# A change to a kernel

A Trainium2 kernel in raw Bass. Each change is traced through the code before it is run; then its result is given, and at the end why.

## The inputs

The reference program's inputs, by name, type and shape:

~~~text
L0_attn_y_all: float32 [2, 2048, 256]
L0_attn_Wq: float32 [256, 256]
L0_attn_bq: float32 [256]
L0_attn_Wk: float32 [256, 256]
L0_attn_bk: float32 [256]
L0_attn_Wv: float32 [256, 256]
L0_attn_bv: float32 [256]
L0_attn_Wo: float32 [256, 256]
L0_attn_bo: float32 [256]
L0_ffn_W_r: float32 [256, 256]
L0_ffn_W_k: float32 [256, 256]
L0_ffn_W_v: float32 [256, 256]
L0_ffn_mu_r: float32 [256]
L0_ffn_mu_k: float32 [256]
~~~

## The kernel

This version passes the check below. Parts that the changes do not touch are left out, as marked.

~~~python
import concourse.bass as bass
from concourse import mybir
from contextlib import ExitStack
def attention_channel_mix_block(nc, y, wq, bq, wk, bk, wv, bv, wo, bo, w_r, w_k, w_v, mu_r, mu_k, out):
    f32, f32r, bf16 = mybir.dt.float32, mybir.dt.float32r, mybir.dt.bfloat16
    ALU, ACT = mybir.AluOpType, mybir.ActivationFunctionType
    B, T, C = y.shape
    P = 128
    KC = C // P
    TG = 4
    GW = TG * P
    GB = T // GW
    NG = B * GB
    NX = 4
    NT = 2
    SCALE = float(C) ** -0.5
    MASKED = 1.0e30
# ... lines 18 to 24 stand in the diff
        return 0 <= s < NS and STEPS[s][1] == STEPS[s][0] % GB
    def width(s):
        return (STEPS[s][2] + 1) * P if diagonal(s) else GW
# ... lines 28 to 51 stand in the diff
                out_ += [("apply", G, t) for t in range(TG) if s == at[0] - 2 + t // 2]
        return out_
    SLOTS = range(-2, END)
    STAGES = {s: stages(s) for s in SLOTS}
    ON_PE = ("xT", "kT", "v", "e", "hT", "kk", "rr", "ff")
    USES = [("xT", 0, 0), ("xT", 0, 1), ("kT", 0, 0), ("kT", 0, 1), ("e", 0, 0), ("v", 0, 0), ("v", 0, 1)]
    USES += [u for s in SLOTS for u in STAGES[s] if u[0] in ON_PE]
# ... lines 59 to 61 left out
    with ctx:
        def sb(name, shape, dt=f32):
            return ctx.enter_context(nc.sbuf_tensor(name, shape, dt))
        def sem(name):
            return ctx.enter_context(nc.semaphore(name))
        x_in = sb("x_in", [P, NX, TG, C])
        xhat = sb("xhat", [P, TG, C])
        o_sum = sb("o_sum", [P, TG, C])
        h_row = sb("h_row", [P, TG, C])
        gate = sb("gate", [P, TG, C])
        xT_hi, xT_lo = sb("xT_hi", [P, NT, KC, GW], f32r), sb("xT_lo", [P, NT, KC, GW], f32r)
        kT_hi, kT_lo = sb("kT_hi", [P, KC, T], f32r), sb("kT_lo", [P, KC, T], f32r)
        v_hi, v_lo = sb("v_hi", [P, T // P, C], f32r), sb("v_lo", [P, T // P, C], f32r)
        e_row = sb("e_row", [P, T])
        prob = sb("prob", [P, 2, GW])
        pT_hi, pT_lo = sb("pT_hi", [P, 2, GW], f32r), sb("pT_lo", [P, 2, GW], f32r)
        hT = sb("hT", [P, KC, GW + 1])
        mix = sb("mix", [P, 2 * KC, GW])
        mix_hi, mix_lo = sb("mix_hi", [P, 2 * KC, GW], f32r), sb("mix_lo", [P, 2 * KC, GW], f32r)
        act_hi, act_lo = sb("act_hi", [P, KC, GW], f32r), sb("act_lo", [P, KC, GW], f32r)
# ... lines 82 to 93 stand in the diff
        minus_half = sb("minus_half", [P, TG])
        stats = sb("stats", [P, TG, 6])
        mean_var = sb("mean_var", [P, TG, 2])
        var_eps = sb("var_eps", [P, TG])
        rstd = sb("rstd", [P, TG])
        stats2 = sb("stats2", [P, TG, 6])
        mean_var2 = sb("mean_var2", [P, TG, 2])
# ... lines 101 to 109 stand in the diff
        raw_ffn = mix[:, 0:3, :].rearrange("p m (k c) -> p m k c", k=KC)
        wkT, wqT = [prob[:, i, :].rearrange("p (k c) -> p k c", k=KC) for i in range(2)]
        wvT = hT[:, 0, 0:GW].rearrange("p (k c) -> p k c", k=KC)
        bo_rows = gate[:, 0, :]
        mask_f = gate[:, 1, 0:P]
        bank_s, bank_p, bank_o, bank_g = [
            [ctx.enter_context(nc.psum_tensor(f"{n}{i}", [P, GW], f32)) for i in range(2)] for n in ("S", "PT", "O", "G")]
        ffn_bank = (bank_p[0], bank_p[1], bank_o[0])
# ... lines 118 to 133 stand in the diff
            "squared act_high act_split r_ready gate_ready ff_ready ff_used out_ready").split()]
        block = ctx.enter_context(nc.Block())
        def halves(w):
            return w.rearrange("(k p) c -> p k c", p=P)
        @block.sync
# ... lines 139 to 150 stand in the diff
            for G in range(2, NX):
                load(G)
            for G in range(NG):
                for i in range(2):
                    sp.wait_ge(out_ready, 2 * G + i + 1)
                    if i == 1 and G + NX < NG:
                        load(G + NX)
                    t = G * TG + 2 * i
                    sp.dma_start(out_t[:, t:t + 2, :], gate[:, 2 * i:2 * i + 2, :]).then_inc(stored, 16)
            sp.wait_ge(stored, 32 * NG)
        @block.gpsimd
        def _(pool):
            g = nc.gpsimd
            g.memset(ident[:], 0.0).then_inc(const_ready, 1)
            g.memset(minus_half[:], -0.5).then_inc(const_ready, 1)
            g.memset(mask_f, 0.0).then_inc(const_ready, 1)
            pool.wait_ge(const_ready, 3)
            g.affine_select(out=ident[:], in_=ident[:], compare_op=ALU.not_equal, fill=1.0, base=0,
                            pattern=[[-1, P]], channel_multiplier=1).then_inc(const_ready, 1)
            g.affine_select(out=mask_f, in_=mask_f, compare_op=ALU.is_ge, fill=MASKED, base=0,
                            pattern=[[-1, P]], channel_multiplier=1).then_inc(const_ready, 1)
# ... lines 172 to 174 left out
            def rsqrt(mv, ve, rs, ready, eps_done, done, count, tiles):
                pool.wait_ge(ready, count)
                g.tensor_scalar(ve[:, tiles], mv[:, tiles, 1], EPS, None, ALU.add).then_inc(eps_done, 1)
                pool.wait_ge(eps_done, count)
                g.tensor_tensor(rs[:, tiles], ve[:, tiles], minus_half[:, tiles], ALU.pow).then_inc(done, 1)
            def rsqrt1(G):
                rsqrt(mean_var, var_eps, rstd, var1_ready, eps1_ready, rstd1_ready, G + 1, slice(0, TG))
            def rsqrt2(G, p):
                rsqrt(mean_var2, var_eps2, rstd2, var2_ready, eps2_ready, rstd2_ready, TG * G + p + 1, slice(p, p + 1))
            def add_bias(G, i):
                pool.wait_ge(xhat_ready, TG * G + 2 * i + 2)
                if G == 0 and i == 0:
                    pool.wait_ge(bias_ready, 1)
# ... lines 188 to 203 stand in the diff
                add_bias(G, 0)
                add_bias(G, 1)
# ... lines 206 to 222 stand in the diff
            with nc.allow_non_contiguous_dma(reason="vectors of 256 numbers, once"):
                for i, vec in enumerate((bq, bk, bv, mu_r, mu_k)):
                    sc.dma_start(cols[:, i, :], vec.rearrange("(k p) -> p k", p=P)).then_inc(col_loaded, 16)
            for i, (dst, src) in enumerate(((wkT, bank_p[0]), (wqT, bank_p[1]), (wvT, bank_s[0]))):
                sc.wait_ge(fold_ready, i + 1)
                a.activation(dst, src[:].rearrange("p (k c) -> p k c", k=KC), ACT.Copy).then_inc(fold_moved, 1)
            def high(dst, src, done, **kw):
                a.activation(dst, src, ACT.Copy, **kw).then_inc(done, 1)
            def pairs(bank):
                return bank[:].rearrange("p (t c) -> p t c", c=C)
            def xT_part(G, h):
                sc.wait_ge(xT_ready, KC * G + h + 1)
                if G >= NT and h == 0:
                    sc.wait_ge(s_ready, FIRST[G - NT + 1])
                high(xT_hi[:, G % NT, h], bank_of("xT", G, h)[:], xT_high)
# ... lines 238 to 246 left out
            def v_part(G, i):
                sc.wait_ge(v_ready, 2 * G + i + 1)
                if G >= GB and i == 0:
                    sc.wait_ge(o_ready, chunk_free(G))
                t = (G % GB) * TG + 2 * i
                high(v_hi[:, t:t + 2, :], pairs(bank_of("v", G, i)), v_high)
            def e_part(G):
                sc.wait_ge(e_ready, G + 1)
                if G >= GB:
                    sc.wait_ge(s_used, chunk_free(G))
                g0 = (G % GB) * GW
                a.activation(e_row[:, g0:g0 + GW], bank_of("e", G, 0)[:], ACT.Identity, bias=e_const[:, 0:1]).then_inc(e_copied, 1)
            def exps(s):
# ... lines 260 to 309 stand in the diff
            for i in range(2):
                v_part(0, i)
            for i in range(3):
                sc.wait_ge(ffn_ready, i + 1)
                high(ffn_hi[:, i], pairs(ffn_bank[i]), ffn_high, scale=FFN_SCALE[i])
            for s in SLOTS:
                if 0 <= s + 1 < NS:
# ... lines 317 to 337 left out
        def _(dve):
            v = nc.vector
            def low(dst, src, hi, done):
                v.tensor_tensor(dst, src, hi.bitcast(f32), ALU.subtract).then_inc(done, 1)
            def ln1_stats(G, t):
                if t == 0:
                    dve.wait_ge(x_loaded[G % NX], 16 * (G // NX + 1))
                v.bn_stats(stats[:, t, :], x_in[:, G % NX, t, :]).then_inc(stat1, 1)
                if t == TG - 1:
                    dve.wait_ge(stat1, TG * (G + 1))
                    for u in range(TG):
                        last = v.bn_aggr(mean_var[:, u, :], stats[:, u, :])
                    last.then_inc(var1_ready, 1)
            def ln1_apply(G, t):
                if t == 0:
# ... lines 353 to 358 stand in the diff
                dve.wait_ge(xT_high, KC * G + h + 1)
                low(xT_lo[:, G % NT, h], bank_of("xT", G, h)[:], xT_hi[:, G % NT, h], xT_split)
            def kT_part(G, h):
                dve.wait_ge(kT_high, KC * G + h + 1)
                g0 = (G % GB) * GW
                v.scalar_tensor_tensor(kT_lo[:, h, g0:g0 + GW], bank_of("kT", G, h)[:], bkq[:, h:h + 1],
                                       kT_hi[:, h, g0:g0 + GW].bitcast(f32), ALU.add, ALU.subtract).then_inc(kT_split, 1)
            def v_part(G, i):
# ... lines 367 to 372 stand in the diff
                ln1_apply(0, t)
# ... lines 374 to 381 stand in the diff
            v.scalar_tensor_tensor(wkq_lo[:], bank_s[1][:].rearrange("p (k c) -> p k c", k=KC), -SCALE,
                                   wkq_hi[:].bitcast(f32), ALU.mult, ALU.subtract).then_inc(fold_split, 1)
# ... lines 384 to 398 stand in the diff
                v_part(0, i)
            for i in range(3):
                dve.wait_ge(ffn_high, i + 1)
                v.scalar_tensor_tensor(ffn_lo[:, i], ffn_bank[i][:].rearrange("p (k c) -> p k c", k=KC), FFN_SCALE[i],
                                       ffn_hi[:, i].bitcast(f32), ALU.mult, ALU.subtract).then_inc(ffn_split, 1)
            v.memset(hT[:, :, 0:1], 0.0).then_inc(prev_ready, 1)
            def scores(s):
                G, c, p = STEPS[s]
                w = width(s)
                if diagonal(s) and p == 0:
                    dve.wait_ge(e_copied, G + 1)
                dve.wait_ge(s_ready, s + 1)
                before = LARGEST if c == 0 else neg_max[:, (c - 1) % 2, p:p + 1]
                v.tensor_tensor_reduce(out=prob[:, s % 2, 0:w], in0=bank_s[s % 2][:, 0:w], in1=e_row[:, c * GW:c * GW + w],
                                       scale=1.0, scalar=before, op0=ALU.add, op1=ALU.min,
                                       accum_out=neg_max[:, c % 2, p:p + 1]).then_inc(s_used, 1)
            def pT_part(s):
                G, c, p = STEPS[s]
                w = width(s)
# ... lines 418 to 425 stand in the diff
                dve.wait_ge(o_ready, s + 1)
# ... lines 427 to 433 stand in the diff
                n = TG * G + p + 1
                x1 = x_in[:, G % NX, p, :]
                v.reciprocal(inv_sum[:, p:p + 1], row_sum[:, p:p + 1]).then_inc(inv_ready, 1)
                dve.wait_ge(inv_ready, n)
                dve.wait_ge(o_added, s + 1)
                dve.wait_ge(xb_ready, 2 * G + p // 2 + 1)
                v.scalar_tensor_tensor(x1, o_sum[:, p, :], inv_sum[:, p:p + 1], x1, ALU.mult, ALU.add).then_inc(x1_ready, 1)
                dve.wait_ge(x1_ready, n)
                v.bn_stats(stats2[:, p, :], x1).then_inc(stat2, 1)
                dve.wait_ge(stat2, n)
                v.bn_aggr(mean_var2[:, p, :], stats2[:, p, :]).then_inc(var2_ready, 1)
            def h_part(s):
                G, c, p = STEPS[s]
                dve.wait_ge(rstd2_ready, TG * G + p + 1)
                if G > 0 and p == 0:
# ... lines 449 to 472 stand in the diff
                if 0 <= s + 1 < NS:
                    pT_part(s + 1)
                if diagonal(s - 2):
                    h_part(s - 2)
                if diagonal(s - 1):
                    x1_part(s - 1)
                for stage, G, i in STAGES[s]:
                    if stage == "stats":
                        ln1_stats(G, i)
                    elif stage == "apply":
                        ln1_apply(G, i)
                    elif stage == "xT":
                        xT_part(G, i)
                    elif stage == "kT":
# ... lines 487 to 494 stand in the diff
                    o_part(s)
        @block.tensor
        def _(pe):
            mm = nc.tensor.matmul
            def product(dst, parts, then=None):
                last = None
                for n, (a_hi, a_lo, b_hi, b_lo) in enumerate(parts):
                    end = n == len(parts) - 1
                    mm(dst, a_hi, b_hi, start=n == 0, stop=False)
                    if then and n == 0:
                        mm(then[0], then[1], then[2], start=False, stop=False)
                    mm(dst, a_hi, b_lo, start=False, stop=False)
                    last = mm(dst, a_lo, b_hi, start=False, stop=end)
                return last
            def project(dst, w_hi, w_lo, cols_, x_hi, x_lo):
                return product(dst, [(w_hi[:, k, cols_], w_lo[:, k, cols_], x_hi[:, k, :], x_lo[:, k, :]) for k in range(KC)])
            def by_rows(dst, i, x_hi, x_lo, w_hi, w_lo):
                for t in range(2 * i, 2 * i + 2):
                    rows = slice(t * P, (t + 1) * P)
# ... lines 514 to 568 stand in the diff
                keys = slice(c * GW, c * GW + max(width(s), 2 * P))
                if s >= 2:
                    pe.wait_ge(s_used, s - 1)
                if p == 0:
                    pe.wait_ge(xT_split, KC * (G + 1))
                bank, mask = bank_s[s % 2], None
                if diagonal(s):
                    if p == 0:
                        pe.wait_ge(kT_split, KC * (G + 1))
# ... lines 578 to 581 left out
            def pT(s):
                pe.wait_ge(exp_done, s + 1)
                for b in range(width(s) // P):
                    last = nc.tensor.transpose(bank_p[s % 2][:, b * P:(b + 1) * P], prob[:, s % 2, b * P:(b + 1) * P], ident[:])
                last.then_inc(pT_ready, 1)
            def pv(s):
                G, c, p = STEPS[s]
                pe.wait_ge(pT_split, s + 1)
                if s >= 2:
                    pe.wait_ge(o_added, s - 1)
                if diagonal(s) and p == 0:
                    pe.wait_ge(v_split, 2 * (G + 1))
                product(bank_o[s % 2][:, 0:C],
                        [(pT_hi[:, s % 2, b * P:(b + 1) * P], pT_lo[:, s % 2, b * P:(b + 1) * P],
# ... lines 596 to 635 stand in the diff
            pe.wait_ge(ffn_loaded, 48)
            pe.wait_ge(bias_ready, 1)
            for i in range(3):
                for k in range(KC):
                    for d in range(KC):
                        last = nc.tensor.transpose(ffn_bank[i][:, k * C + d * P:k * C + (d + 1) * P],
                                                   raw_ffn[:, i, d, k * P:(k + 1) * P], ident[:])
                last.then_inc(ffn_ready, 1)
# ... lines 644 to 687 left out
~~~

## The check

Each version is built for the chip and then run in the instruction-level simulator with its race detector on. The run must end, and the outputs must be finite and agree with the reference within bounds. A version can fail by a data race, a semaphore race, a deadlock, NaN or inf, wrong values, a read of memory that it has not written, or a refusal by the build. The simulator fills memory that was never written with NaN and refuses most reads of bytes that still belong to an earlier tile. The race detector takes semaphore waits and drains, with what follows from them, as order. Queue order serves between TensorE's matmuls and transposes, except in the row-tile case below; on another engine it does not order a compute instruction's write after an earlier compute instruction's read, whatever the distance. It also counts as data races, when nothing orders them, two engines on one PSUM bank and 32-partition quadrant, reads included; two matmuls from different row tiles of one tiling mode into one bank and quadrant; and two Pool instructions in which different Q7 cores both read or both write the same 16 partitions, the cores being counted from each operand's start partition. A wait on an engine's compute instruction covers its earlier compute instructions. Most reads of SBUF or PSUM bytes last written under another tensor's name are refused, padding included.

## Change 1, to the kernel above

~~~diff
--- before.py
+++ after.py
@@ -18,7 +18,8 @@
     LARGEST = 3.0e38
     FFN_SCALE = (1.0, 1.0, 0.5)
     EPS = 1e-5
-    STEPS = [(G, c, p) for G in range(NG) for c in range(G % GB + 1) for p in range(TG)]
+    STEPS = [(G, c, p) for G in range(NG - 1) for c in range(G % GB + 1) for p in range(TG)]
+    STEPS += [(NG - 1, c, p) for p0 in range(0, TG, 2) for c in range(GB) for p in (p0, p0 + 1)]
     NS = len(STEPS)
     FIRST = [sum(TG * (g % GB + 1) for g in range(G)) for G in range(NG + 1)]
     def diagonal(s):
@@ -28,24 +29,35 @@
     def chunk_free(G):
         g = G % GB
         return FIRST[G - g - 1] + TG * (g + 1)
+    JOBS = [(G, 0, TG) for G in range(NG - 1)] + [(NG - 1, 0, TG // 2), (NG - 1, TG // 2, TG // 2)]
+    LAST = len(JOBS) - 1
+    def span(J):
+        return slice(JOBS[J][1] * P, (JOBS[J][1] + JOBS[J][2]) * P)
+    def pair(J, i):
+        return (JOBS[J][0] * TG + JOBS[J][1]) // 2 + i
     XT_AT = {1: (-1, -1), 2: (7, 7), 3: (19, 19), 4: (28, 28), 5: (38, 38), 6: (46, 47), 7: (59, 60)}
-    KT_AT = {1: (0, 1), 2: (8, 10), 3: (21, 22), 4: (30, 31), 5: (39, 40), 6: (53, 55), 7: (65, 67)}
-    V_AT = {1: (2, 3), 2: (11, 12), 3: (24, 25), 4: (34, 35), 5: (41, 43), 6: (56, 57), 7: (68, 72)}
-    E_AT = {1: 4, 2: 15, 3: 27, 4: 36, 5: 44, 6: 57, 7: 73}
-    HT_AT = {0: 6, 1: 14, 2: 26, 3: 42, 4: 48, 5: 54, 6: 66, 7: NS + 1}
-    KK_AT = {0: (9, 9), 1: (17, 17), 2: (29, 29), 3: (45, 45), 4: (51, 51), 5: (58, 58), 6: (69, 69), 7: (NS + 3, NS + 3)}
-    RR_AT = {0: (10, 11), 1: (18, 20), 2: (30, 31), 3: (46, 47), 4: (52, 52), 5: (59, 60), 6: (70, 71), 7: (NS + 4, NS + 4)}
-    FF_AT = {0: (12, 13), 1: (22, 23), 2: (32, 33), 3: (49, 50), 4: (55, 56), 5: (62, 63), 6: (74, 75), 7: (NS + 5, NS + 5)}
+    KT_AT = {1: (0, 1), 2: (8, 10), 3: (21, 22), 4: (30, 31), 5: (39, 40), 6: (53, 55), 7: (61, 63)}
+    V_AT = {1: (2, 3), 2: (11, 12), 3: (24, 25), 4: (34, 35), 5: (41, 43), 6: (56, 57), 7: (67, 68)}
+    E_AT = {1: 4, 2: 15, 3: 27, 4: 36, 5: 44, 6: 57, 7: 65}
+    HT_AT = [6, 14, 26, 42, 48, 54, 66, 74, NS + 1]
+    KK_AT = [(9, 9), (17, 17), (29, 29), (45, 45), (51, 51), (58, 58), (69, 69), (77, 77), (NS + 3, NS + 3)]
+    RR_AT = [(10, 11), (18, 20), (30, 31), (46, 47), (52, 52), (59, 60), (70, 71), (79,), (NS + 4,)]
+    FF_AT = [(12, 13), (22, 23), (32, 33), (49, 50), (55, 56), (62, 64), (72, 73), (NS,), (NS + 5,)]
     END = NS + 6
     def stages(s):
         out_ = []
-        for G, at in HT_AT.items():
-            out_ += [("hT", G, h) for h in range(KC) if s == at]
-            out_ += [("mix", G, KC * (s - at - 1) + h) for h in range(KC) if s in (at + 1, at + 2)]
-        for name, table in (("kk", KK_AT), ("rr", RR_AT), ("ff", FF_AT), ("xT", XT_AT), ("kT", KT_AT), ("v", V_AT)):
+        for J, at in enumerate(HT_AT):
+            out_ += [("hT", J, h) for h in range(KC) if s == at]
+            out_ += [("mix", J, KC * (s - at - 1) + h) for h in range(KC) if s in (at + 1, at + 2)]
+        for name, table in (("kk", KK_AT), ("rr", RR_AT), ("ff", FF_AT)):
+            for J, at in enumerate(table):
+                out_ += [(name, J, i) for i in range(len(at)) if at[i] == s]
+        for name, table in (("xT", XT_AT), ("kT", KT_AT), ("v", V_AT)):
             for G, at in table.items():
                 out_ += [(name, G, h) for h in range(2) if at[h] == s]
-        out_ += [("e", G, 0) for G, at in E_AT.items() if at == s]
+        for G, at in E_AT.items():
+            out_ += [("dot", G, t) for t in range(TG) if s == at - 1]
+            out_ += [("e", G, 0)] if s == at else []
         for G, at in XT_AT.items():
             if G > 1:
                 out_ += [("stats", G, t) for t in range(TG) if s == at[0] - 4]
@@ -82,12 +94,14 @@
         act = mix[:, 0:KC, :]
         wkq_hi, wkq_lo = sb("wkq_hi", [P, KC, C], f32r), sb("wkq_lo", [P, KC, C], f32r)
         wvo_hi, wvo_lo = sb("wvo_hi", [P, KC, C], f32r), sb("wvo_lo", [P, KC, C], f32r)
-        we_hi, we_lo = sb("we_hi", [P, KC, 1], f32r), sb("we_lo", [P, KC, 1], f32r)
+        we_row = sb("we_row", [P, C])
         ffn_hi, ffn_lo = sb("ffn_hi", [P, 3, KC, C], f32r), sb("ffn_lo", [P, 3, KC, C], f32r)
         cols = sb("cols", [P, 7, KC])
         BQ, BK, BV, MU_R, MU_K, OM_R, OM_K = range(7)
         bkq = sb("bkq", [P, KC])
         e_const = sb("e_const", [P, 1])
+        e_col = sb("e_col", [P, TG])
+        scratch = sb("scratch", [P, C])
         b_out = sb("b_out", [P, C])
         ident = sb("ident", [P, P])
         ident_b, mask_b = sb("ident_b", [P, P], bf16), sb("mask_b", [P, P], bf16)
@@ -101,9 +115,9 @@
         var_eps2 = sb("var_eps2", [P, TG])
         rstd2 = sb("rstd2", [P, TG])
         neg_max = sb("neg_max", [P, 2, TG])
-        alpha = sb("alpha", [P, TG])
+        alpha = sb("alpha", [P, 2, TG])
         row_sum = sb("row_sum", [P, TG])
-        part_sum = sb("part_sum", [P, TG])
+        part_sum = sb("part_sum", [P, 2, TG])
         inv_sum = sb("inv_sum", [P, TG])
         raw_k, raw_q = h_row[:, 0:2, :], h_row[:, 2:4, :]
         raw_v, raw_o = o_sum[:, 0:2, :], o_sum[:, 2:4, :]
@@ -118,16 +132,16 @@
         def bank_of(*use):
             return bank_g[USES.index(use) % 2]
         x_loaded = [sem(f"x_loaded{i}") for i in range(NX)]
-        (w_loaded, col_loaded, ffn_loaded, stored, const_ready, fold_ready, fold_moved, fold_split,
-         bias_ready, ffn_ready, ffn_high, ffn_split, om_ready, stat1, var1_ready, eps1_ready, rstd1_ready, xhat_ready, xb_ready,
-         xT_ready, xT_high, xT_split, kT_ready, kT_high, kT_split, v_ready, v_high, v_split,
+        (wkq_loaded, wvo_loaded, bo_loaded, col_loaded, ffn_loaded, stored, const_ready, fold_ready, fold_moved, fold_split,
+         bias_ready, ffn_ready, ffn_high, ffn_split, om_ready, row_ready, stat1, var1_ready, eps1_ready, rstd1_ready, xhat_ready, xb_ready,
+         xT_ready, xT_high, xT_split, kT_ready, kT_high, kT_split, v_ready, v_high, v_split, dotted,
          e_ready, e_copied, s_ready, s_used, exp_done, pT_ready, pT_high,
          pT_split, sum_done, inv_ready, o_ready, o_added, x1_ready, stat2, var2_ready, eps2_ready, rstd2_ready,
          h_ready, hT_ready, mu_done, prev_ready, mixed, mix_high, mix_split, k_ready, k_relu,
          squared, act_high, act_split, r_ready, gate_ready, ff_ready, ff_used, out_ready) = [sem(n) for n in (
-            "w_loaded col_loaded ffn_loaded stored const_ready fold_ready fold_moved fold_split "
-            "bias_ready ffn_ready ffn_high ffn_split om_ready stat1 var1_ready eps1_ready rstd1_ready xhat_ready xb_ready "
-            "xT_ready xT_high xT_split kT_ready kT_high kT_split v_ready v_high v_split "
+            "wkq_loaded wvo_loaded bo_loaded col_loaded ffn_loaded stored const_ready fold_ready fold_moved fold_split "
+            "bias_ready ffn_ready ffn_high ffn_split om_ready row_ready stat1 var1_ready eps1_ready rstd1_ready xhat_ready xb_ready "
+            "xT_ready xT_high xT_split kT_ready kT_high kT_split v_ready v_high v_split dotted "
             "e_ready e_copied s_ready s_used exp_done pT_ready pT_high "
             "pT_split sum_done inv_ready o_ready o_added x1_ready stat2 var2_ready eps2_ready rstd2_ready "
             "h_ready hT_ready mu_done prev_ready mixed mix_high mix_split k_ready k_relu "
@@ -139,12 +153,12 @@
         def _(sp):
             def load(G):
                 sp.dma_start(x_in[:, G % NX], y_t[:, G * TG:(G + 1) * TG, :]).then_inc(x_loaded[G % NX], 16)
-            sp.dma_start(raw_k, halves(wk)).then_inc(w_loaded, 16)
-            sp.dma_start(raw_q, halves(wq)).then_inc(w_loaded, 16)
+            sp.dma_start(raw_k, halves(wk)).then_inc(wkq_loaded, 16)
+            sp.dma_start(raw_q, halves(wq)).then_inc(wkq_loaded, 16)
             load(0)
-            sp.dma_start(raw_v, halves(wv)).then_inc(w_loaded, 16)
-            sp.dma_start(raw_o, halves(wo)).then_inc(w_loaded, 16)
-            sp.dma_start(bo_rows, bo.rearrange("(a c) -> a c", a=1).to_broadcast([P, C])).then_inc(w_loaded, 16)
+            sp.dma_start(raw_v, halves(wv)).then_inc(wvo_loaded, 16)
+            sp.dma_start(raw_o, halves(wo)).then_inc(wvo_loaded, 16)
+            sp.dma_start(bo_rows, bo.rearrange("(a c) -> a c", a=1).to_broadcast([P, C])).then_inc(bo_loaded, 16)
             load(1)
             for i, w in enumerate((w_k, w_r, w_v)):
                 sp.dma_start(raw_ffn[:, i], halves(w)).then_inc(ffn_loaded, 16)
@@ -188,16 +202,19 @@
                 for t in range(2 * i, 2 * i + 2):
                     last = g.tensor_tensor(x_in[:, G % NX, t, :], x_in[:, G % NX, t, :], b_out[:], ALU.add)
                 last.then_inc(xb_ready, 1)
-            def mix_low(G, j):
-                pool.wait_ge(mix_high, 2 * KC * G + j + 1)
-                g.tensor_tensor(mix_lo[:, j], mix[:, j], mix_hi[:, j].bitcast(f32), ALU.subtract).then_inc(mix_split, 1)
-            def act_low(G, h):
-                pool.wait_ge(act_high, KC * G + h + 1)
-                g.tensor_tensor(act_lo[:, h], act[:, h], act_hi[:, h].bitcast(f32), ALU.subtract).then_inc(act_split, 1)
-            def add_x1(G, i):
-                pool.wait_ge(ff_used, 2 * G + i + 1)
-                rows = slice(2 * i, 2 * i + 2)
-                g.tensor_tensor(gate[:, rows, :], gate[:, rows, :], x_in[:, G % NX, rows, :], ALU.add).then_inc(out_ready, 1)
+            def mix_low(J, j):
+                r = span(J)
+                pool.wait_ge(mix_high, 2 * KC * J + j + 1)
+                g.tensor_tensor(mix_lo[:, j, r], mix[:, j, r], mix_hi[:, j, r].bitcast(f32), ALU.subtract).then_inc(mix_split, 1)
+            def act_low(J, h):
+                r = span(J)
+                pool.wait_ge(act_high, KC * J + h + 1)
+                g.tensor_tensor(act_lo[:, h, r], act[:, h, r], act_hi[:, h, r].bitcast(f32), ALU.subtract).then_inc(act_split, 1)
+            def add_x1(J, i):
+                pool.wait_ge(ff_used, pair(J, i) + 1)
+                t = JOBS[J][1] + 2 * i
+                g.tensor_tensor(gate[:, t:t + 2, :], gate[:, t:t + 2, :], x_in[:, JOBS[J][0] % NX, t:t + 2, :], ALU.add)\
+                    .then_inc(out_ready, 1)
             rsqrt1(0)
             rsqrt1(1)
             for G in range(2):
@@ -206,17 +223,17 @@
             for s in SLOTS:
                 if diagonal(s - 1):
                     rsqrt2(STEPS[s - 1][0], STEPS[s - 1][2])
-                for stage, G, i in STAGES[s]:
+                for stage, n, i in STAGES[s]:
                     if stage == "stats" and i == TG - 1:
-                        rsqrt1(G)
+                        rsqrt1(n)
                     elif stage == "apply" and i % 2:
-                        add_bias(G, i // 2)
-                    elif stage == "mix":
-                        mix_low(G, i)
-                    elif stage == "kk":
-                        act_low(G, i)
-                    elif stage == "ff":
-                        add_x1(G, i)
+                        add_bias(n, i // 2)
+                    elif stage == "mix" and n < LAST:
+                        mix_low(n, i)
+                    elif stage == "kk" and n < LAST:
+                        act_low(n, i)
+                    elif stage == "ff" and n < LAST:
+                        add_x1(n, i)
         @block.scalar
         def _(sc):
             a = nc.scalar
@@ -260,50 +277,52 @@
                 G, c, p = STEPS[s]
                 w = width(s)
                 sc.wait_ge(s_used, s + 1)
-                acc = row_sum if c == 0 else part_sum
+                total = row_sum[:, p:p + 1] if c == 0 else part_sum[:, c % 2, p:p + 1]
                 if c > 0:
-                    a.activation(alpha[:, p:p + 1], neg_max[:, (c - 1) % 2, p:p + 1], ACT.Exp,
+                    a.activation(alpha[:, c % 2, p:p + 1], neg_max[:, (c - 1) % 2, p:p + 1], ACT.Exp,
                                  bias=neg_max[:, c % 2, p:p + 1], scale=-1.0)
                 a.activation(prob[:, s % 2, 0:w], prob[:, s % 2, 0:w], ACT.Exp, bias=neg_max[:, c % 2, p:p + 1], scale=-1.0,
-                             accum_out=acc[:, p:p + 1]).then_inc(exp_done, 1)
+                             accum_out=total).then_inc(exp_done, 1)
             def pT_part(s):
                 w = width(s)
                 sc.wait_ge(pT_ready, s + 1)
                 high(pT_hi[:, s % 2, 0:w], bank_p[s % 2][:, 0:w], pT_high)
-            def hT_part(G, h):
-                sc.wait_ge(hT_ready, KC * G + h + 1)
-                if G > 0 and h == 0:
+            def hT_part(J, h):
+                G, r = JOBS[J][0], span(J)
+                sc.wait_ge(hT_ready, KC * J + h + 1)
+                if J > 0 and h == 0:
                     sc.wait_ge(prev_ready, G + 1)
-                    sc.wait_ge(act_split, KC * G)
-                bank = bank_of("hT", G, h)
-                a.activation(hT[:, h, 1:GW + 1], bank[:], ACT.Copy)
+                    sc.wait_ge(act_split, KC * J)
+                bank = bank_of("hT", J, h)
+                a.activation(hT[:, h, r.start + 1:r.stop + 1], bank[:, r], ACT.Copy)
                 for j, mu in ((h, MU_K), (KC + h, MU_R)):
-                    last = a.activation(mix[:, j], bank[:], ACT.Copy, scale=cols[:, mu, h:h + 1])
+                    last = a.activation(mix[:, j, r], bank[:, r], ACT.Copy, scale=cols[:, mu, h:h + 1])
                 last.then_inc(mu_done, 1)
-            def mix_part(G, j):
-                sc.wait_ge(mixed, 2 * KC * G + j + 1)
-                high(mix_hi[:, j], mix[:, j], mix_high)
-            def kk_part(G, h):
-                sc.wait_ge(k_ready, KC * G + h + 1)
-                a.activation(act[:, h], bank_of("kk", G, h)[:], ACT.Relu).then_inc(k_relu, 1)
-                sc.wait_ge(k_relu, KC * G + h + 1)
-                a.activation(act[:, h], act[:, h], ACT.Square).then_inc(squared, 1)
-                sc.wait_ge(squared, KC * G + h + 1)
-                high(act_hi[:, h], act[:, h], act_high)
-            def rr_part(G, i):
-                sc.wait_ge(r_ready, 2 * G + i + 1)
-                if G > 0:
-                    sc.wait_ge(stored, 32 * G)
-                a.activation(gate[:, 2 * i:2 * i + 2, :], pairs(bank_of("rr", G, i)), ACT.Tanh, scale=0.5).then_inc(gate_ready, 1)
-            for h in range(KC):
-                xT_part(0, h)
+            def mix_part(J, j):
+                r = span(J)
+                sc.wait_ge(mixed, 2 * KC * J + j + 1)
+                high(mix_hi[:, j, r], mix[:, j, r], mix_high)
+            def kk_part(J, h):
+                n, r = KC * J + h + 1, span(J)
+                sc.wait_ge(k_ready, n)
+                a.activation(act[:, h, r], bank_of("kk", J, h)[:, r], ACT.Relu).then_inc(k_relu, 1)
+                sc.wait_ge(k_relu, n)
+                a.activation(act[:, h, r], act[:, h, r], ACT.Square).then_inc(squared, 1)
+                sc.wait_ge(squared, n)
+                high(act_hi[:, h, r], act[:, h, r], act_high)
+            def rr_part(J, i):
+                t = JOBS[J][1] + 2 * i
+                sc.wait_ge(r_ready, pair(J, i) + 1)
+                if J > 0:
+                    sc.wait_ge(stored, 32 * JOBS[J][0])
+                a.activation(gate[:, t:t + 2, :], pairs(bank_of("rr", J, i)), ACT.Tanh, scale=0.5).then_inc(gate_ready, 1)
             sc.wait_ge(fold_ready, 4)
             high(wkq_hi[:], pairs(bank_s[1]), fold_moved, scale=-SCALE)
             sc.wait_ge(fold_ready, 5)
             for h in range(KC):
                 high(wvo_hi[:, h, :], (bank_o[0], bank_o[1])[h][:, 0:C], fold_moved)
-            sc.wait_ge(fold_ready, 6)
-            high(we_hi[:], bank_p[0][:, 0:KC].rearrange("p (k a) -> p k a", a=1), fold_moved, scale=-SCALE)
+            for h in range(KC):
+                xT_part(0, h)
             for h in range(KC):
                 kT_part(0, h)
             e_part(0)
@@ -353,6 +372,7 @@
                     dve.wait_ge(rstd1_ready, G + 1)
                     if G > 0:
                         dve.wait_ge(xT_ready, KC * G)
+                        dve.wait_ge(dotted, TG * G)
                 v.tensor_scalar(xhat[:, t, :], x_in[:, G % NX, t, :], mean_var[:, t, 0:1], rstd[:, t:t + 1],
                                 ALU.subtract, ALU.mult).then_inc(xhat_ready, 1)
             def xT_part(G, h):
@@ -367,6 +387,16 @@
                 dve.wait_ge(v_high, 2 * G + i + 1)
                 t = (G % GB) * TG + 2 * i
                 low(v_lo[:, t:t + 2, :], bank_of("v", G, i)[:].rearrange("p (t c) -> p t c", c=C), v_hi[:, t:t + 2, :], v_split)
+            def e_dot(G, t):
+                if t == 0:
+                    dve.wait_ge(row_ready, 1)
+                    dve.wait_ge(xhat_ready, TG * (G + 1))
+                    if G > 0:
+                        dve.wait_ge(e_ready, G)
+                if G + t > 0:
+                    dve.wait_ge(dotted, TG * G + t)
+                v.tensor_tensor_reduce(out=scratch[:], in0=xhat[:, t, :], in1=we_row[:], scale=1.0, scalar=0.0,
+                                       op0=ALU.mult, op1=ALU.add, accum_out=e_col[:, t:t + 1]).then_inc(dotted, 1)
             for t in range(TG):
                 ln1_stats(0, t)
             for t in range(TG):
@@ -374,8 +404,6 @@
             dve.wait_ge(col_loaded, 80)
             v.tensor_scalar(cols[:, OM_R:OM_K + 1, :], cols[:, MU_R:MU_K + 1, :], -1.0, 1.0, ALU.mult, ALU.add)\
                 .then_inc(om_ready, 1)
-            for h in range(KC):
-                xT_part(0, h)
             for t in range(TG):
                 ln1_stats(1, t)
             dve.wait_ge(fold_moved, 4)
@@ -384,15 +412,20 @@
             dve.wait_ge(fold_moved, 6)
             for h in range(KC):
                 last = v.tensor_tensor(wvo_lo[:, h, :], bank_o[h][:, 0:C], wvo_hi[:, h, :].bitcast(f32), ALU.subtract)
-            dve.wait_ge(fold_moved, 7)
-            v.scalar_tensor_tensor(we_lo[:], bank_p[0][:, 0:KC].rearrange("p (k a) -> p k a", a=1), -SCALE,
-                                   we_hi[:].bitcast(f32), ALU.mult, ALU.subtract).then_inc(fold_split, 1)
-            v.tensor_scalar(e_const[:], bank_p[0][:, 2 * KC:2 * KC + 1], -SCALE, None, ALU.mult)
-            v.tensor_scalar(bkq[:], bank_p[0][:, KC:2 * KC], -SCALE, None, ALU.mult).then_inc(fold_split, 1)
+            last.then_inc(fold_split, 1)
+            dve.wait_ge(fold_ready, 6)
+            v.tensor_scalar(e_const[:], bank_p[0][:, KC:KC + 1], -SCALE, None, ALU.mult)
+            v.tensor_scalar(we_row[:], bank_p[0][:, C:2 * C], -SCALE, None, ALU.mult).then_inc(row_ready, 1)
+            v.tensor_scalar(bkq[:], bank_p[0][:, 0:KC], -SCALE, None, ALU.mult).then_inc(fold_split, 1)
+            dve.wait_ge(bo_loaded, 16)
+            dve.wait_ge(fold_ready, 7)
+            v.tensor_tensor(b_out[:], bank_p[1][:, 0:C], bo_rows, ALU.add).then_inc(bias_ready, 1)
+            for h in range(KC):
+                xT_part(0, h)
+            for t in range(TG):
+                e_dot(0, t)
             for t in range(TG):
                 ln1_apply(1, t)
-            dve.wait_ge(fold_ready, 7)
-            v.tensor_tensor(b_out[:], bank_p[1][:, 0:C], bo_rows, ALU.add).then_inc(bias_ready, 1)
             for h in range(KC):
                 kT_part(0, h)
             for i in range(2):
@@ -418,8 +451,8 @@
                 dve.wait_ge(pT_high, s + 1)
                 low(pT_lo[:, s % 2, 0:w], bank_p[s % 2][:, 0:w], pT_hi[:, s % 2, 0:w], pT_split)
                 if c > 0:
-                    v.scalar_tensor_tensor(row_sum[:, p:p + 1], row_sum[:, p:p + 1], alpha[:, p:p + 1],
-                                           part_sum[:, p:p + 1], ALU.mult, ALU.add).then_inc(sum_done, 1)
+                    v.scalar_tensor_tensor(row_sum[:, p:p + 1], row_sum[:, p:p + 1], alpha[:, c % 2, p:p + 1],
+                                           part_sum[:, c % 2, p:p + 1], ALU.mult, ALU.add).then_inc(sum_done, 1)
             def o_part(s):
                 G, c, p = STEPS[s]
                 o = bank_o[s % 2][:, 0:C]
@@ -427,7 +460,7 @@
                 if c == 0:
                     v.tensor_copy(o_sum[:, p, :], o).then_inc(o_added, 1)
                 else:
-                    v.scalar_tensor_tensor(o_sum[:, p, :], o_sum[:, p, :], alpha[:, p:p + 1], o,
+                    v.scalar_tensor_tensor(o_sum[:, p, :], o_sum[:, p, :], alpha[:, c % 2, p:p + 1], o,
                                            ALU.mult, ALU.add).then_inc(o_added, 1)
             def x1_part(s):
                 G, c, p = STEPS[s]
@@ -449,24 +482,38 @@
                     dve.wait_ge(hT_ready, KC * G)
                 v.tensor_scalar(h_row[:, p, :], x_in[:, G % NX, p, :], mean_var2[:, p, 0:1], rstd2[:, p:p + 1],
                                 ALU.subtract, ALU.mult).then_inc(h_ready, 1)
-            def mix_part(G, j):
+            def mix_part(J, j):
+                (G, t0, n), r = JOBS[J], span(J)
                 h, om = j % KC, (OM_K, OM_R)[j // KC]
-                dve.wait_ge(mu_done, KC * G + h + 1)
+                dve.wait_ge(mu_done, KC * J + h + 1)
                 if j == 0:
                     dve.wait_ge(prev_ready, G + 1)
-                v.scalar_tensor_tensor(mix[:, j], hT[:, h, 0:GW], cols[:, om, h:h + 1], mix[:, j],
+                v.scalar_tensor_tensor(mix[:, j, r], hT[:, h, r], cols[:, om, h:h + 1], mix[:, j, r],
                                        ALU.mult, ALU.add).then_inc(mixed, 1)
                 if j == 2 * KC - 1 and G + 1 < NG:
-                    dve.wait_ge(mixed, 2 * KC * (G + 1))
+                    dve.wait_ge(mixed, 2 * KC * (J + 1))
                     if (G + 1) % GB == 0:
                         v.memset(hT[:, :, 0:1], 0.0).then_inc(prev_ready, 1)
                     else:
                         v.tensor_copy(hT[:, :, 0:1], hT[:, :, GW:GW + 1]).then_inc(prev_ready, 1)
-            def ff_part(G, i):
-                dve.wait_ge(gate_ready, 2 * G + i + 1)
-                dve.wait_ge(ff_ready, 2 * G + i + 1)
-                rows = gate[:, 2 * i:2 * i + 2, :].rearrange("p t c -> p (t c)")
-                v.scalar_tensor_tensor(rows, rows, 1.0, bank_of("ff", G, i)[:], ALU.add, ALU.mult).then_inc(ff_used, 1)
+            def mix_low(J, j):
+                r = span(J)
+                dve.wait_ge(mix_high, 2 * KC * J + j + 1)
+                low(mix_lo[:, j, r], mix[:, j, r], mix_hi[:, j, r], mix_split)
+            def act_low(J, h):
+                r = span(J)
+                dve.wait_ge(act_high, KC * J + h + 1)
+                low(act_lo[:, h, r], act[:, h, r], act_hi[:, h, r], act_split)
+            def ff_part(J, i):
+                n, t = pair(J, i) + 1, JOBS[J][1] + 2 * i
+                dve.wait_ge(gate_ready, n)
+                dve.wait_ge(ff_ready, n)
+                rows = gate[:, t:t + 2, :].rearrange("p t c -> p (t c)")
+                v.scalar_tensor_tensor(rows, rows, 1.0, bank_of("ff", J, i)[:], ALU.add, ALU.mult).then_inc(ff_used, 1)
+                if J == LAST:
+                    dve.wait_ge(ff_used, n)
+                    v.tensor_tensor(gate[:, t:t + 2, :], gate[:, t:t + 2, :], x_in[:, JOBS[J][0] % NX, t:t + 2, :], ALU.add)\
+                        .then_inc(out_ready, 1)
             for s in SLOTS:
                 if s + 2 < NS:
                     scores(s + 2)
@@ -487,8 +534,16 @@
                         kT_part(G, i)
                     elif stage == "v":
                         v_part(G, i)
+                    elif stage == "dot":
+                        e_dot(G, i)
                     elif stage == "mix":
                         mix_part(G, i)
+                        if G == LAST and i > 0:
+                            mix_low(G, i - 1)
+                        if G == LAST and i == 2 * KC - 1:
+                            mix_low(G, i)
+                    elif stage == "kk" and G == LAST:
+                        act_low(G, i)
                     elif stage == "ff":
                         ff_part(G, i)
                 if 0 <= s < NS:
@@ -514,55 +569,60 @@
                     last = product(dst[:, (t % 2) * C:(t % 2 + 1) * C],
                                    [(x_hi[:, k, rows], x_lo[:, k, rows], w_hi[:, k, :], w_lo[:, k, :]) for k in range(KC)])
                 return last
-            def free(use):
+            def free(*use):
                 n = USES.index(use)
                 if n < 2:
                     return
-                stage, G, i = USES[n - 2]
-                done = {"xT": xT_split, "kT": kT_split, "v": v_split, "hT": mu_done,
-                        "kk": k_relu, "rr": gate_ready, "ff": ff_used}
+                stage, g, i = USES[n - 2]
                 if stage == "e":
-                    pe.wait_ge(e_copied, G + 1)
+                    pe.wait_ge(e_copied, g + 1)
+                elif stage in ("rr", "ff"):
+                    pe.wait_ge({"rr": gate_ready, "ff": ff_used}[stage], pair(g, i) + 1)
                 else:
-                    pe.wait_ge(done[stage], 2 * G + i + 1)
-            def transposes(bank, src, h):
-                for t in range(TG):
+                    pe.wait_ge({"xT": xT_split, "kT": kT_split, "v": v_split, "hT": mu_done, "kk": k_relu}[stage], 2 * g + i + 1)
+            def transposes(bank, src, h, tiles):
+                for t in tiles:
                     last = nc.tensor.transpose(bank[:, t * P:(t + 1) * P], src[:, t, h * P:(h + 1) * P], ident[:])
                 return last
             def xT(G, h):
-                free(("xT", G, h))
+                free("xT", G, h)
                 pe.wait_ge(xhat_ready, TG * (G + 1))
-                transposes(bank_of("xT", G, h), xhat, h).then_inc(xT_ready, 1)
+                transposes(bank_of("xT", G, h), xhat, h, range(TG)).then_inc(xT_ready, 1)
             def kT(G, h):
-                free(("kT", G, h))
+                free("kT", G, h)
                 pe.wait_ge(xT_split, KC * (G + 1))
                 project(bank_of("kT", G, h)[:], wkq_hi, wkq_lo, slice(h * P, (h + 1) * P),
                         xT_hi[:, G % NT], xT_lo[:, G % NT]).then_inc(kT_ready, 1)
             def vv(G, i):
-                free(("v", G, i))
+                free("v", G, i)
                 by_rows(bank_of("v", G, i), i, xT_hi[:, G % NT], xT_lo[:, G % NT], wvo_hi, wvo_lo).then_inc(v_ready, 1)
             def e(G):
-                free(("e", G, 0))
-                product(bank_of("e", G, 0)[:],
-                        [(we_hi[:, k, :].to_broadcast([P, P]), we_lo[:, k, :].to_broadcast([P, P]),
-                          xT_hi[:, G % NT, k, :], xT_lo[:, G % NT, k, :]) for k in range(KC)]).then_inc(e_ready, 1)
-            def hTr(G, h):
-                free(("hT", G, h))
-                pe.wait_ge(h_ready, TG * (G + 1))
-                transposes(bank_of("hT", G, h), h_row, h).then_inc(hT_ready, 1)
-            def kk(G, h):
-                free(("kk", G, h))
-                pe.wait_ge(mix_split, 2 * KC * G + KC)
-                project(bank_of("kk", G, h)[:], ffn_hi[:, 0], ffn_lo[:, 0], slice(h * P, (h + 1) * P),
-                        mix_hi[:, 0:KC], mix_lo[:, 0:KC]).then_inc(k_ready, 1)
-            def rr(G, i):
-                free(("rr", G, i))
-                pe.wait_ge(mix_split, 2 * KC * (G + 1))
-                by_rows(bank_of("rr", G, i), i, mix_hi[:, KC:], mix_lo[:, KC:], ffn_hi[:, 1], ffn_lo[:, 1]).then_inc(r_ready, 1)
-            def ff(G, i):
-                free(("ff", G, i))
-                pe.wait_ge(act_split, KC * (G + 1))
-                by_rows(bank_of("ff", G, i), i, act_hi, act_lo, ffn_hi[:, 2], ffn_lo[:, 2]).then_inc(ff_ready, 1)
+                free("e", G, 0)
+                pe.wait_ge(dotted, TG * (G + 1))
+                bank = bank_of("e", G, 0)
+                for t in range(TG):
+                    last = nc.tensor.transpose(bank[:, t * P:(t + 1) * P], e_col[:, t:t + 1].to_broadcast([P, P]), ident[:])
+                last.then_inc(e_ready, 1)
+            def hTr(J, h):
+                G, t0, n = JOBS[J]
+                free("hT", J, h)
+                pe.wait_ge(h_ready, TG * G + t0 + n)
+                transposes(bank_of("hT", J, h), h_row, h, range(t0, t0 + n)).then_inc(hT_ready, 1)
+            def kk(J, h):
+                r = span(J)
+                free("kk", J, h)
+                pe.wait_ge(mix_split, 2 * KC * J + KC)
+                project(bank_of("kk", J, h)[:, r], ffn_hi[:, 0], ffn_lo[:, 0], slice(h * P, (h + 1) * P),
+                        mix_hi[:, 0:KC, r], mix_lo[:, 0:KC, r]).then_inc(k_ready, 1)
+            def rr(J, i):
+                free("rr", J, i)
+                pe.wait_ge(mix_split, 2 * KC * (J + 1))
+                by_rows(bank_of("rr", J, i), JOBS[J][1] // 2 + i, mix_hi[:, KC:], mix_lo[:, KC:], ffn_hi[:, 1], ffn_lo[:, 1])\
+                    .then_inc(r_ready, 1)
+            def ff(J, i):
+                free("ff", J, i)
+                pe.wait_ge(act_split, KC * (J + 1))
+                by_rows(bank_of("ff", J, i), JOBS[J][1] // 2 + i, act_hi, act_lo, ffn_hi[:, 2], ffn_lo[:, 2]).then_inc(ff_ready, 1)
             def scores(s):
                 G, c, p = STEPS[s]
                 rows = slice(p * P, (p + 1) * P)
@@ -596,40 +656,45 @@
                           v_hi[:, c * TG + b, :], v_lo[:, c * TG + b, :]) for b in range(width(s) // P)])\
                     .then_inc(o_ready, 1)
             pe.wait_ge(const_ready, 7)
-            for i, (raw, bank, need) in enumerate(((raw_k, bank_p[0], 32), (raw_q, bank_p[1], 32), (raw_v, bank_s[0], 80))):
-                pe.wait_ge(w_loaded, need if i else 80)
+            for i, (raw, bank) in enumerate(((raw_k, bank_p[0]), (raw_q, bank_p[1]), (raw_v, bank_s[0]))):
+                if i == 0:
+                    pe.wait_ge(wkq_loaded, 32)
+                elif i == 2:
+                    pe.wait_ge(wvo_loaded, 32)
                 for d in range(KC):
                     for k in range(KC):
                         last = nc.tensor.transpose(bank[:, d * C + k * P:d * C + (k + 1) * P], raw[:, k, d * P:(d + 1) * P], ident[:])
                 last.then_inc(fold_ready, 1)
-            pe.wait_ge(fold_moved, 3)
-            for h in range(KC):
-                xT(0, h)
+            pe.wait_ge(fold_moved, 2)
             for h in range(KC):
                 for d in range(KC):
                     last = mm(bank_s[1][:, h * C:(h + 1) * C], wkT[:, d, h * P:(h + 1) * P], wqT[:, d, :], start=d == 0, stop=d == KC - 1)
             last.then_inc(fold_ready, 1)
+            pe.wait_ge(fold_moved, 3)
             for h in range(KC):
                 for d in range(KC):
                     last = mm(bank_o[h][:, 0:C], wvT[:, d, h * P:(h + 1) * P], raw_o[:, d, :], start=d == 0, stop=d == KC - 1)
             last.then_inc(fold_ready, 1)
             pe.wait_ge(col_loaded, 80)
-            for dst, left, vec in ((0, wkT, BQ), (KC, wqT, BK)):
-                for h in range(KC):
-                    for d in range(KC):
-                        last = mm(bank_p[0][:, dst + h:dst + h + 1], left[:, d, h * P:(h + 1) * P], cols[:, vec, d:d + 1],
-                                  start=d == 0, stop=d == KC - 1)
+            for h in range(KC):
+                for d in range(KC):
+                    last = mm(bank_p[0][:, h:h + 1], wqT[:, d, h * P:(h + 1) * P], cols[:, BK, d:d + 1],
+                              start=d == 0, stop=d == KC - 1)
             for d in range(KC):
-                last = mm(bank_p[0][:, 2 * KC:2 * KC + 1], cols[:, BK, d:d + 1].to_broadcast([P, P]), cols[:, BQ, d:d + 1],
+                last = mm(bank_p[0][:, KC:KC + 1], cols[:, BK, d:d + 1].to_broadcast([P, P]), cols[:, BQ, d:d + 1],
+                          start=d == 0, stop=d == KC - 1)
+            for d in range(KC):
+                last = mm(bank_p[0][:, C:2 * C], cols[:, BQ, d:d + 1].to_broadcast([P, P]), wkT[:, d, :],
                           start=d == 0, stop=d == KC - 1)
             last.then_inc(fold_ready, 1)
             for d in range(KC):
                 last = mm(bank_p[1][:, 0:C], cols[:, BV, d:d + 1].to_broadcast([P, P]), raw_o[:, d, :], start=d == 0, stop=d == KC - 1)
             last.then_inc(fold_ready, 1)
-            pe.wait_ge(fold_split, 1)
+            for h in range(KC):
+                xT(0, h)
+            pe.wait_ge(fold_split, 3)
             for h in range(KC):
                 kT(0, h)
-            pe.wait_ge(fold_split, 3)
             e(0)
             for i in range(2):
                 vv(0, i)
~~~

### Trace

1. Hunks in order.
 - STEPS: the last group (G=7) is split into p pairs.
 - JOBS/span/pair: nine FFN jobs. J=7 and J=8 are the halves of group 7. Slot tables are new, and a "dot" stage is added.
 - Buffers: we_row, e_col and scratch are new. alpha and part_sum gain a c%2 axis.
 - Semaphores: w_loaded becomes wkq_loaded, wvo_loaded and bo_loaded. row_ready and dotted are new.
 - SP: loads increment the split semaphores.
 - Pool: mix_low, act_low and add_x1 work per job, and only for n < LAST.
 - ACT: parts use span(J). The startup order moves xT_part(0) later.
 - DVE: e_dot, fold changes, mix_low, act_low, and a final add into gate for J == LAST.
 - PE: e by transposes of e_col, partial-bank jobs, and a reordered fold.

2. Constants. The tables give NG=8, GB=4, KC=2 and C=256. FIRST is 0, 4, 12, 24, 40, 44, 52, 64, 80, and NS=80. Steps 64..71 are p=0,1 with c=0..3, and 72..79 are p=2,3. The diagonals of G=7 are 70, 71, 78 and 79. Each group still has its own step total, so FIRST holds.

3. Does neg_max survive a distance of two steps? exps(s) reads slot (c-1)%2, and scores(s+2) writes the same slot. DVE issues scores(s+2) in slot s, after pT_part(s) in slot s-1 waited `pT_high, s + 1`. That follows from exp_done(s+1), whose instruction comes after the alpha activation. scores(s+2) reads the value of scores(s), and PE waited s_used(s+1) before s_ready(s+3). Both directions close.

4. Are alpha and part_sum safe? The same c%2 slot is written again by exps(s+4), which waits s_used(s+5). scores(s+4) is issued in slot s+2, behind o_part(s) in slot s. The second axis covers the shorter distance.

5. Startup. PE waits wkq_loaded 32 for both wk and wq, and wvo_loaded 32 for both wv and wo, so each wait takes a full count. DVE waits bo_loaded 16 before reading bo_rows. bank_p[0] takes fold results in columns 0:3 and 256:512, after fold_moved 3 moved wkT out. fold_moved 2 covers wkT and wqT, which precede the product into bank_s[1]. The counts of fold_split are 1 (wkq_lo), 2 (wvo_lo) and 3 (bkq), and PE waits 3 before kT(0). ACT moves wkq_hi as fold_moved 4 and wvo_hi as 5 and 6, which match the DVE waits. This closes.

6. The e path. e_dot writes e_col, with dotted waited between trips. PE waits dotted 4(G+1) and transposes a broadcast [P,P], which puts the per-row value along the columns on all partitions. scratch is rewritten only after the dotted wait. e_col is rewritten after `e_ready, G`. xhat is rewritten after `dotted, TG * G`. we_row is the broadcast of bq times wkT, scaled by -SCALE, and row_ready is waited before it is read. The operands are fp32 in SBUF. Closes.

7. Job slices. For J=7, r is 0:256 and hT columns 1..256 are written. For J=8, r is 256:512, mix reads hT columns 256..511, and column 256 came from J=7. mu_done for J=8 is an ACT increment after J=7's writes. by_rows gets i=0 for J=7 and i=1 for J=8, so `(t % 2) * C` fills a whole bank. pair gives 14 and 15. hTr(7) waits h_ready 30, after p=0,1. kk(8) waits mix_split 34. Closes.

8. Two engines now increment mix_split and act_split. Can DVE's increments for J=8 stand in for Pool's for J=7? ACT hT_part(8) waits act_split 16, reached only after Pool's act_low(7, 1), which is behind mix_low(7, 3). DVE's J=8 increments need mix_high of J=8, which follows that. Both are ordered.

9. out_ready also has two incrementers now. Pool does `g.tensor_tensor(gate...).then_inc(out_ready, 1)` for J=7, raising it to 15. DVE does `v.tensor_tensor(gate[:, t:t + 2, :], ...).then_inc(out_ready, 1)` for J=8. SP waits `out_ready, 2 * G + i + 1`, which is 15 and then 16. Is DVE's increment after Pool's? Before its add, DVE waits gate_ready 16, ff_ready 16 and ff_used 16.
 - gate_ready 16: rr_part(8) waits r_ready 16 and stored 224. The stores of groups 0..6 give that, needing out_ready 14 only.
 - ff_ready 16: ff(8) waits act_split 18, whose last two increments are DVE's own. free names the use two back, kk or rr of J=8.
 - mix_split 36 ends with DVE's own increments too. act_split 16 is Pool's act_low(7) in slot 77, before add_x1(7) in slot 80.
 - rstd2_ready 32 is Pool's rsqrt2 for step 79. Pool runs it at slot 80 before the stages, so it also precedes add_x1(7, 0).
No wait links add_x1(7, 0) to DVE's last add. If Pool is late, SP's wait for 15 is met by DVE's increment, and the DMA of gate rows 0:2 starts before Pool has added x1. The ff slots 80 and 85 are only issue positions, not order.

10. A second place: row_sum at the tail. `reciprocal(... row_sum[:, p:p + 1])` in x1_part(78) runs in DVE slot 79. pT_part(78) wrote row_sum in slot 77, behind scores(79). Usually pT_part(s+2) covers that write, but there is no step 80. h_part(77) used to wait rstd2_ready after bn_aggr of step 77, and now 77 (c=2) is not diagonal. The waits between are o_ready 78, pT_high 80 and o_ready 79. They reach low(78) through pT_split 79, which precedes the row_sum write. sum_done is not waited in any printed line. The Trainium skill's Vector engine page says the DRAIN does not make a same-engine read-after-write safe, but also that one intervening DVE op removed the stale read. Here several ops intervene, so whether this counts depends on the detector's view of distance.

11. Weighing. The out_ready ambiguity is structural: the increments of two engines into one semaphore are unordered, and the wait for 15 can be met by either. It holds whatever the timing. The row_sum read lies earlier in the run and could be reported as a data race instead, but four DVE instructions stand between write and read. Values would probably be right in an ordinary schedule. The forecast is a semaphore race on out_ready, with a data race as the nearest alternative.

Verdict before the run: it fails with a semaphore race (chance of passing: 8 in 100).

### Result

The version failed with a data race.

~~~text
RaceCondition: Single-core race (core 0)
READ(row_sum) without proper synchronization with prior op WRITE(row_sum) which is DVE instruction #786, but this READ is only synchronized with DVE instructions through #785.
Prior Instruction I-2618 : DVE TensorScalarPtr out=[dt.float32@row_sum_set+2:[[4, 128], [1, 1]]] in=[dt.float32@row_sum_set+2:[[4, 128], [1, 1]], dt.float32@alpha_set+6:[[8, 128], [1, 1]], dt.float32@part_sum_set+6:[[8, 128], [1, 1]]] op0=AluOpType.mult reverse0=False op1=AluOpType.add reverse1=False apply_transpose=False is_tensor_scalar_addr=False is_scalar_tensor_tensor=True is_tensor_tensor_scan=False negate_second_output=False  update:S[sum_done]++1
Current Instruction I-2626 : DVE Reciprocal out=[dt.float32@inv_sum_set+2:[[4, 128], [1, 1]]] in=[dt.float32@row_sum_set+2:[[4, 128], [1, 1]]]  update:S[inv_ready]++1
~~~

## Trying a fix

Step 10 found it: offset 2 is `p` = 2, #786 is `pT_part(78)`'s `sum_done` instruction, and waits reach only #785, its `low`. The existing `o_added` wait covers #786 but follows `reciprocal`; it must precede it. Step 9's unordered `out_ready` increments also need a wait.

~~~diff
--- before.py
+++ after.py
@@ -467,7 +467,7 @@
                 n = TG * G + p + 1
                 x1 = x_in[:, G % NX, p, :]
+                dve.wait_ge(o_added, s + 1)
                 v.reciprocal(inv_sum[:, p:p + 1], row_sum[:, p:p + 1]).then_inc(inv_ready, 1)
                 dve.wait_ge(inv_ready, n)
-                dve.wait_ge(o_added, s + 1)
                 dve.wait_ge(xb_ready, 2 * G + p // 2 + 1)
                 v.scalar_tensor_tensor(x1, o_sum[:, p, :], inv_sum[:, p:p + 1], x1, ALU.mult, ALU.add).then_inc(x1_ready, 1)
@@ -513,4 +513,5 @@
                 if J == LAST:
                     dve.wait_ge(ff_used, n)
+                    dve.wait_ge(out_ready, n - 1)
                     v.tensor_tensor(gate[:, t:t + 2, :], gate[:, t:t + 2, :], x_in[:, JOBS[J][0] % NX, t:t + 2, :], ALU.add)\
                         .then_inc(out_ready, 1)
~~~

`o_part(s)` follows `pT_part(s)` on DVE, so `o_added` at `s + 1` covers the `row_sum` write before `reciprocal`. With `n` = 16, DVE waits for Pool's fifteenth `out_ready`, which orders its own increment after the counted ones. Pool's add needs only `ff_used` 15, raised in slot 80, before DVE's wait in slot 85, so no cycle appears. The remaining risk is a fault in job 8 that the early stop hid, or in left-out lines. Chance of passing: 84 in 100.

The patched version passed the check.

The pass confirms that both hunks together satisfy the check; it was not run on a chip. The first hunk cures the `row_sum` race; the second orders DVE's last `out_ready` increment. The `out_ready` hunk was not tested alone. The forecast's "needs only `ff_used` 15" is false: in slot 80 Pool first waits for `var2_ready` 32, from `x1_part(79)`, but still before DVE's slot 85. The `reciprocal` now waits for `o_part(s)`, and DVE's last add can no longer overlap Pool's.

## Why change 1 failed

By the check's rule, waits and drains order a read on the Vector engine after its writer; intervening instructions do not. Before the change, `h_part(77)` waited for Pool's answer to a `bn_aggr` issued after the write. On a chip harm from this read is unlikely: the Trainium skill's Vector engine page measured stale reads between consecutive operations and says one intervening operation removes them.

The trace in hindsight. Step 10 found the pair, the lost wait and the exact reach, then left the result to "the detector's view of distance". The check as stated takes "semaphore waits and drains, with what follows from them, as order", which gives intervening instructions no weight, so the read was already a race.

Step 11 ranked it below `out_ready` because that fault was called structural. The missing wait is just as fixed by the code, and the read lies in slot 79, before either of the last `out_ready` increments, so it is met first.

Step 9's second fault is sound on the code: DVE's increment was ordered neither after SP's wait for 15 nor after Pool's increment that the wait counts. No run reports it. The patched version orders it after Pool's fifteenth.

To carry over. When a change reorders steps, recheck each same-engine read after write whose order came from another step's wait. Here step 78 had no diagonal step just before it and no step two later to supply one. Outside TensorE, intervening instructions are no substitute under this checker.
